# A change to a kernel

A Trainium2 kernel in Tile. Each change is traced through the code before it is run; then its result is given, and at the end why.

## The inputs

From the reference program:

~~~python
kernel_name = 'mk_conv_preact_d2_conv_nchw48_bc757a'
def setup_inputs(seed: int = 0):
    np.random.seed(seed)
    _w = jnp.asarray
    def _rec_inputs():
        import jax
        import jax.numpy as jnp
        _gk = jax.random.key(seed)
        x = -0.0004039 + 1 * jax.random.normal(jax.random.fold_in(_gk, 1), (32, 48, 64, 128), jnp.float32)
        return x
    x = _rec_inputs()
    def _L0_conv_setup():
        import jax, jax.numpy as jnp
        import numpy as np
        B, C, H, W = (32, 48, 64, 128)
        K = 5
        def _conv1d(x, w, b):
            y = jax.lax.conv_general_dilated(x, w, window_strides=(1,), padding=[(2, 2)], dimension_numbers=('NCH', 'OIH', 'NCH'))
            return y + b[None, :, None]
        key = jax.random.key(seed)
        ks = jax.random.split(key, 7)
        s = 0.02
        return {'x': jax.random.normal(ks[0], (B, C, H, W), dtype=jnp.float32), 'down_w': jax.random.normal(ks[1], (C, C, K), dtype=jnp.float32) * s, 'down_b': jax.random.normal(ks[2], (C,), dtype=jnp.float32) * s, 'right_w': jax.random.normal(ks[3], (C, C, K), dtype=jnp.float32) * s, 'right_b': jax.random.normal(ks[4], (C,), dtype=jnp.float32) * s, 'left_w': jax.random.normal(ks[5], (C, C, K), dtype=jnp.float32) * s, 'left_b': jax.random.normal(ks[6], (C,), dtype=jnp.float32) * s}
    _L0_conv_all = _L0_conv_setup()
    _L0_conv_in = {k: v for k, v in _L0_conv_all.items() if k in ('down_w', 'down_b', 'right_w', 'right_b', 'left_w', 'left_b', )}
    del _L0_conv_all
    def _L1_conv_setup():
        import jax, jax.numpy as jnp
        import numpy as np
        B, C, H, W = (32, 48, 64, 128)
        K = 5
        def _conv1d(x, w, b):
            y = jax.lax.conv_general_dilated(x, w, window_strides=(1,), padding=[(2, 2)], dimension_numbers=('NCH', 'OIH', 'NCH'))
            return y + b[None, :, None]
        key = jax.random.key(seed)
        ks = jax.random.split(key, 7)
        s = 0.02
        return {'x': jax.random.normal(ks[0], (B, C, H, W), dtype=jnp.float32), 'down_w': jax.random.normal(ks[1], (C, C, K), dtype=jnp.float32) * s, 'down_b': jax.random.normal(ks[2], (C,), dtype=jnp.float32) * s, 'right_w': jax.random.normal(ks[3], (C, C, K), dtype=jnp.float32) * s, 'right_b': jax.random.normal(ks[4], (C,), dtype=jnp.float32) * s, 'left_w': jax.random.normal(ks[5], (C, C, K), dtype=jnp.float32) * s, 'left_b': jax.random.normal(ks[6], (C,), dtype=jnp.float32) * s}
    _L1_conv_all = _L1_conv_setup()
    _L1_conv_in = {k: v for k, v in _L1_conv_all.items() if k in ('down_w', 'down_b', 'right_w', 'right_b', 'left_w', 'left_b', )}
    del _L1_conv_all
    return {
        "x": x,
        "L0_conv_down_w": _L0_conv_in["down_w"],
        "L0_conv_down_b": _L0_conv_in["down_b"],
        "L0_conv_right_w": _L0_conv_in["right_w"],
        "L0_conv_right_b": _L0_conv_in["right_b"],
        "L0_conv_left_w": _L0_conv_in["left_w"],
        "L0_conv_left_b": _L0_conv_in["left_b"],
        "L1_conv_down_w": _L1_conv_in["down_w"],
        "L1_conv_down_b": _L1_conv_in["down_b"],
        "L1_conv_right_w": _L1_conv_in["right_w"],
        "L1_conv_right_b": _L1_conv_in["right_b"],
        "L1_conv_left_w": _L1_conv_in["left_w"],
        "L1_conv_left_b": _L1_conv_in["left_b"],
    }
~~~

## The kernel

This version passes the check below. Parts that the changes do not touch are left out, as marked.

~~~python
from contextlib import ExitStack
import concourse.bass as bass
import concourse.tile as tile
from concourse import mybir
from concourse._compat import with_exitstack
F32 = mybir.dt.float32
AF = mybir.ActivationFunctionType
ALU = mybir.AluOpType
C = 48
ODD = 64
P = ODD + C
TAPS = 5
GROUPS = 16
GN_EPS = 1e-5
SIDES = (slice(0, C), slice(ODD, ODD + C))
GB = 8
E8 = 8
FULL = 128
NG = E8 * C // FULL
NQ = 4
LOAD = 16
DOWN, RIGHT, LEFT = range(3)
PIECES = (
    (0, 0, 48, 0, 0),
    (1, 0, 48, 0, 48),
    (2, 0, 32, 0, 96),
    (2, 32, 48, 1, 0),
    (3, 0, 48, 1, 16),
# ... lines 29 to 49 left out
    for e, c0, c1, i, p0 in PIECES:
# ... lines 51 to 56 left out
        at, to, n = mine[0]
# ... lines 58 to 66 left out
PHASES = (
# ... lines 68 to 80 left out
JOINED = (8, 9)
# ... lines 82 to 91 left out
):
    nc = tc.nc
    B, _, H, W = x.shape
    NK = W // E8
    NH = H // E8
    KQ = NK // NQ
    WQ = W // NQ
    N = NK * GB
    RUN = KQ * GB
    LINE = E8 * RUN
    UNIT = NH * LINE
    SLOT = 2 * NG * UNIT
    HALF = H // 2
    NGRP = B // GB
    BN = 512
    CHANNEL = H * W * GB
    PAD = 1024
    WEIGHTS = NG * NG * FULL
    PR = C * H // FULL
    NBN = PR * W // BN
# ... lines 112 to 114 left out
    stat_pool = ctx.enter_context(tc.tile_pool(name="stat", bufs=1))
    dram = ctx.enter_context(tc.tile_pool(name="dram", bufs=1, space=bass.MemoryType.DRAM))
    ps_step = ctx.enter_context(
        tc.tile_pool(name="ps_step", bufs=1, space=bass.MemoryType.PSUM)
    )
    ps_rows = ctx.enter_context(
        tc.tile_pool(name="ps_rows", bufs=1, space=bass.MemoryType.PSUM)
    )
    ps_stat = ctx.enter_context(
        tc.tile_pool(name="ps_stat", bufs=1, space=bass.MemoryType.PSUM)
    )
    def const(shape, name):
        return cpool.tile(shape, F32, tag=name, name=name)
    arena = const([FULL, 3 * SLOT + 4 * UNIT], "arena")
    slot = [arena[:, i * SLOT : (i + 1) * SLOT] for i in range(3)]
    stage = arena[:, 3 * SLOT :].rearrange("p (i n) -> p i n", i=4)
    early = const([FULL, 3 * WEIGHTS + NG * N + BN], "early")
# ... lines 132 to 138 left out
    mask_x = const([FULL, FULL], "mask_x")
    maskp = const([FULL, NG, FULL], "maskp")
# ... lines 141 to 145 left out
    junk = early[:, 3 * WEIGHTS + NG * N :]
# ... lines 147 to 151 left out
    source = [
# ... lines 153 to 164 left out
    taps = [
        [dram.tile([C, TAPS, C], F32, tag=f"taps{i}{j}", name=f"taps{i}{j}") for j in range(3)]
        for i in range(2)
    ]
    spill = [
        dram.tile([2 * NG, FULL, UNIT], F32, tag=f"spill{i}", name=f"spill{i}")
        for i in range(4)
    ]
    HELD = (2, 1, 0)
    held = {
        (j, half): dram.tile([NG, FULL, UNIT], F32, tag=f"held{j}{half}", name=f"held{j}{half}")
        for j in HELD
        for half in range(2)
    }
    def by_row(t, e, h0, h1):
        t = t.rearrange("c (i q a e n) -> e a c i q n", i=E8, q=NQ, a=NH, e=E8)[e, h0 // E8]
        t = t[:, h0 % E8 : h0 % E8 + h1 - h0]
        return t.rearrange("c i q n -> c (i q) n")
    def whole_row(t, e, h0, h1):
        t = t.rearrange("c (i a e n) -> e a c i n", i=E8, a=NH, e=E8)[e, h0 // E8]
        return t[:, h0 % E8 : h0 % E8 + h1 - h0]
    def x_by_row(t, e, h0, h1):
        t = t.rearrange("(i q) c (a e n) -> e a c i q n", i=E8, a=NH, e=E8)[e, h0 // E8]
# ... lines 188 to 198 stand in the diff
        t = t[q].rearrange("a (i c) (e n) -> e c (a i) n", i=E8, e=E8)
        return t[e, :, h0:h1]
    def by_unit(t, o, j):
        at = [(o * FULL, 0, FULL)]
        if o == NG - 1:
            at = [(6 * C, 0, 2 * C), (5 * C + C // 3, 2 * C, FULL)]
        t = t[j].rearrange("a m n -> m a n")
        return [(t[r : r + p1 - p0], p0, p1) for r, p0, p1 in at]
    def by_line(t):
        return t.rearrange("p (a n) -> p a n", a=NH)
    def x_put(t, r):
        t = t.rearrange("(i q) c (a n) -> i (c a) q n", i=E8, a=NH)[r % E8]
        return t.rearrange("(p r) q n -> r p q n", r=PR // E8)[r // E8]
    def by_col(t, e, j):
        return t.rearrange("c (i q n) -> i q c n", i=E8, q=NQ)[e, j]
    def part_of_rows(t, e, j):
        return t.rearrange("c (i m q n) -> i q c m n", i=E8, q=NQ, n=RUN)[e, j]
    def dma(dst, src, queue=None):
        (queue or nc.sync).dma_start(dst, src)
# ... lines 218 to 235 left out
    coeffs = {}
# ... lines 237 to 244 left out
        for c0, c1, i, p0, at, to, n in WEIGHT_RUNS:
# ... lines 246 to 264 left out
        for e, c0, c1, o, p0 in PIECES:
# ... lines 266 to 268 left out
    def make_masks():
        blocks(mask_x.rearrange("p (g n) -> p g n", g=GROUPS), E8)
        each = mask_in[:, 0]
        blocks(each.rearrange("p (g n) -> p g n", g=GROUPS), C // GROUPS)
        for e, c0, c1, o, p0 in PIECES:
            nc.gpsimd.tensor_copy(maskp[:, o, p0 : p0 + c1 - c0], each[:, c0:c1])
# ... lines 275 to 283 left out
    def stat_tile(shape, name, key):
        return stat_pool.tile(shape, F32, tag=name, name=f"{name}_{key}")
# ... lines 286 to 289 left out
        key = f"r{pair}"
        mv = stat_tile([FULL, NG, 2, GB, 2], "mv_r", key)
        for s, one in enumerate(stats):
            yield from one(mv[:, :, s], slack)
        mv = mv.rearrange("p o s b t -> p o (s b) t")
        mean_p, var_p = mv[:, :, :, 0], mv[:, :, :, 1]
        ps = ps_stat.tile([FULL, 2 * NG + 2, n], F32, tag="ps_stat", name=f"ps_{key}")
        mean, var = ps[:, 2 : 2 + NG], ps[:, 2 + NG :]
# ... lines 298 to 304 left out
        dev, mean_s, var_s, std = (
            half.rearrange("p (g b) -> p g b", g=NG)
            for t in (stats[1].sum, stats[1].dev2)
            for half in t.rearrange("p (t i) q -> t p (i q)", t=2)
        )
# ... lines 310 to 321 left out
        for _ in range(slack):
# ... lines 323 to 333 left out
        for _ in range(slack):
            yield
        scale, offset = (
            stat_pool.tile([FULL, NG, n], F32, tag=f"{t}{key}", name=f"{t}{key}")
            for t in ("scale", "offset")
        )
# ... lines 340 to 350 left out
    def scaling(key, layer, g, averages, slack=0):
        yield from averages(key, slack)
        mean_p, var_p = averages.result
# ... lines 354 to 356 left out
        ps = ps_stat.tile([FULL, 2 + 2 * NG, GB], F32, tag="ps_stat", name=f"ps_{key}")
        both = ps[:, 2:].rearrange("p (o t) b -> p o t b", t=2)
        var, mean = both[:, :, 0], both[:, :, 1]
# ... lines 360 to 366 left out
        scale, offset = (
            stat_pool.tile(
                [FULL, NG, GB], F32, tag=f"{t}{layer}{g % 2}", name=f"{t}{layer}{g}"
            )
            for t in ("scale", "offset")
        )
        coeffs[layer, g] = scale, offset
        dev = spare[:, 0:1]
        if not slack:
            far = ps[:, 1:2]
# ... lines 377 to 384 left out
            r0 = small("std")
# ... lines 386 to 399 left out
        pool.tensor_tensor(dev, dev, var_p, ALU.add)
        yield
        for _ in range(slack):
# ... lines 403 to 405 left out
        var_s = small("var")
        nc.vector.tensor_scalar(var_s, var, GN_EPS, None, ALU.add)
        nc.vector.tensor_copy(mean_s, mean)
        std = small("std")
        nc.scalar.activation(std, var_s, AF.Sqrt)
        yield
        yield
        for _ in range(slack):
            yield
        r0 = std
        nc.vector.reciprocal(r0, std)
        t0 = spare
        pool.tensor_tensor(t0, var_s, r0, ALU.mult)
        pool.tensor_tensor(t0, t0, r0, ALU.mult)
        yield
        pool.tensor_scalar(t0, t0, -0.5, 1.5, ALU.mult, ALU.add)
# ... lines 422 to 427 stand in the diff
            self.mv = stat_tile([FULL, 1, GB, 2], "mv_x", key)
            if nv:
                self.st = stat_tile([FULL, nv, NBN * 6], "bn", key)
            if nv < GB:
                self.sum, self.neg, self.dev2 = (
                    stat_tile([FULL, GB, NBN], f"{n}_x", key)[:, nv:] for n in ("sum", "neg", "dev2")
                )
        def take(self, i, nat, b):
            for n in range(nat.shape[-1] // BN):
                at = slice(6 * (i + n), 6 * (i + n + 1))
                nc.vector.bn_stats(self.st[:, b, at], nat[:, b, n * BN : (n + 1) * BN])
        def aggregate(self, b):
            nc.vector.bn_aggr(self.mv[:, 0, b], self.st[:, b])
        def take_others(self, i, nat):
            k = nat.shape[-1] // BN
            for square in (False, True):
                for b in range(self.nv, GB):
                    for n in range(k):
                        at = b - self.nv, slice(i + n, i + n + 1)
                        piece = nat[:, b, n * BN : (n + 1) * BN]
                        if square:
                            nc.scalar.activation(
                                junk,
                                piece,
                                AF.Square,
                                bias=self.neg[:, at[0], at[1]],
                                accum_out=self.dev2[:, at[0], at[1]],
                            )
                        else:
                            nc.scalar.activation(
                                junk,
                                piece,
                                AF.Identity,
                                accum_out=self.sum[:, at[0], at[1]],
                            )
                if not square:
                    at = slice(i, i + k)
                    nc.scalar.mul(self.neg[:, :, at], self.sum[:, :, at], -1.0 / BN)
        def __call__(self, key, slack):
            mv = self.mv
            pool = nc.gpsimd if slack else nc.vector
            yield
            if self.nv < GB:
                n = GB - self.nv
                mean = stat_tile([FULL, GB], "mean_x", key)[:, 0:n]
                nc.vector.tensor_reduce(mean, self.sum, mybir.AxisListType.X, ALU.add)
                nc.vector.tensor_scalar(mean, mean, 1.0 / (NBN * BN), None, ALU.mult)
                nc.vector.tensor_copy(mv[:, 0, self.nv :, 0], mean)
                yield
                dev = self.neg
                pool.tensor_tensor(
                    dev, dev, mean.unsqueeze(2).to_broadcast([FULL, n, NBN]), ALU.add
                )
                pool.tensor_tensor(dev, dev, dev, ALU.mult)
                yield
                pool.tensor_scalar(self.dev2, self.dev2, 1.0 / BN, None, ALU.mult)
                pool.tensor_tensor(dev, dev, self.dev2, ALU.add)
                for _ in range(slack):
                    yield
                var = stat_tile([FULL, GB], "var_x", key)[:, 0:n]
                nc.vector.tensor_reduce(var, dev, mybir.AxisListType.X, ALU.add)
# ... lines 489 to 494 stand in the diff
        def take(self, j, g, nat, b):
            view = nat.rearrange("p (n b) -> p b n", b=GB)
            nc.vector.bn_stats(self.st[:, g * GB + b, 6 * j : 6 * (j + 1)], view[:, b])
        def __call__(self, mv, slack):
            for g in range(NG):
                for b in range(GB):
                    nc.vector.bn_aggr(mv[:, g, b], self.st[:, g * GB + b])
                yield
    class ResultStatsA:
        def __init__(self, key):
            self.key = key
            self.sum, self.neg, self.dev2 = (
                stat_tile([FULL, NG * GB, NQ], n, key) for n in ("sum", "neg", "dev2")
            )
        def take(self, j, g, nat):
            n = UNIT // GB
            view = nat.rearrange("p (n b) -> p b n", b=GB)
            at = slice(g * GB, (g + 1) * GB)
            for b in range(GB):
                i = g * GB + b
                nc.scalar.activation(
                    junk[:, 0:n], view[:, b], AF.Identity, accum_out=self.sum[:, i, j : j + 1]
                )
            nc.scalar.mul(self.neg[:, at, j], self.sum[:, at, j], -1.0 / n)
            for b in range(GB):
                i = g * GB + b
                nc.scalar.activation(
                    junk[:, 0:n],
                    view[:, b],
                    AF.Square,
                    bias=self.neg[:, i, j : j + 1],
                    accum_out=self.dev2[:, i, j : j + 1],
                )
        def __call__(self, mv, slack):
            n = UNIT // GB
            pool = nc.gpsimd
            mean, var = mv[:, :, :, 0], mv[:, :, :, 1]
            sums = stat_tile([FULL, 2, NG, GB], "sums_r", self.key)
            flat = sums[:, 0].rearrange("p g b -> p (g b)")
# ... lines 534 to 537 left out
            dev = self.neg
# ... lines 539 to 547 left out
            flat = sums[:, 1].rearrange("p g b -> p (g b)")
            nc.vector.tensor_reduce(flat, dev, mybir.AxisListType.X, ALU.add)
            nc.vector.tensor_scalar(var, sums[:, 1], 1.0 / NQ, None, ALU.mult)
            yield
    def flat(b):
        return x[b].rearrange("c h w -> (c h w)").rearrange("(p m) -> p m", p=FULL)
    def take_in(g, r0, nat):
        n = nat.shape[-1] // W
        src = x[g * GB : (g + 1) * GB].rearrange("b c h w -> b (c h w)")
        src = src.rearrange("b (p m) -> p b m", p=FULL)
        dma(nat, src[:, :, r0 * W : (r0 + n) * W])
    def permute(nat, r0, perm, engines):
        rows = perm.shape[-1] // (W * GB)
        src = nat.rearrange("p b (r q k e) -> p r q e k b", q=NQ, k=KQ, e=E8)
        dst = perm.rearrange("p (r q e k b) -> p r q e k b", r=rows, q=NQ, e=E8, b=GB)
        for i in range(rows * NQ):
            r, q = divmod(i, NQ)
            eng = engines[i * len(engines) // (rows * NQ)]
            copy = eng.copy if eng is nc.scalar else eng.tensor_copy
            copy(dst[:, r, q], src[:, r0 + r, q])
    def put_out(g, r, perm):
# ... lines 569 to 578 stand in the diff
        first = k
        while first in JOINED:
            first -= 1
        since = k - first
        turned = (since + 1) // 2 % 2 if h < HALF else since % 2
        c = h % HALF // E8
        return HALF // E8 - 1 - c if turned else c
    def rows_at(k, h0, h1):
        places = sorted(place(k, h) for h in range(h0, h1, E8))
        at = places[0] * E8 + h0 % E8
        assert h0 // HALF == (h1 - 1) // HALF and places[-1] - places[0] == len(places) - 1
        return row_views(k)[h0 // HALF][:, :, at : at + h1 - h0]
    def row(k, h):
        return rows_at(k, h, h + 1)[:, :, 0]
    def move_rows(k, h0, h1, to_dram):
        _, layer, g = PHASES[k]
        t = (ups if to_dram else source)[layer][g]
        for h in range(h0, h1, E8):
            end = min(h1, h + E8)
            view = rows_at(k, h, end)
            for o in range(NG):
                for e, c0, c1, p0 in pieces(o):
                    here = view[p0 : p0 + c1 - c0, o]
                    if to_dram and (layer, g) in WHOLE:
                        dma(whole_row(t, e, h, end)[c0:c1], here)
                        continue
                    here = here.rearrange("p h (q n) -> p (h q) n", q=NQ)
# ... lines 606 to 612 stand in the diff
        if turned:
            for h in range(h0, h1, E8):
                take_rows(k, h, h + E8, o)
            return
        view = rows_at(k, h0, h1)
        for e, c0, c1, p0 in pieces(o):
            here = view[p0 : p0 + c1 - c0, o]
            for q in range(NQ):
                dma(
                    here[:, :, q * RUN : (q + 1) * RUN],
                    by_quarter(source[layer][g], e, h0, h1, q)[c0:c1],
                )
    def scale_rows(k, h0, h1, groups=range(NG)):
        _, layer, g = PHASES[k]
        scale, offset = coeffs[layer, g]
        view = rows_at(k, h0, h1).rearrange("p o h (k b) -> p o b (h k)", b=GB)
        for o in groups:
            for b in range(GB):
                args = view[:, o, b], scale[:, o, b : b + 1], offset[:, o, b : b + 1]
                nc.scalar.activation(
                    args[0], args[0], AF.Identity, bias=args[2], scale=args[1]
                )
    def scale_at_once(k, h0, h1, eng, o0=0, o1=NG):
        _, layer, g = PHASES[k]
        view = rows_at(k, h0, h1)[:, o0:o1]
        view = view.rearrange("p o h (k b) -> p o (h k) b", b=GB)
        for t, op in zip(coeffs[layer, g], (ALU.mult, ALU.add)):
            t = t[:, o0:o1].unsqueeze(2).to_broadcast([FULL, o1 - o0, (h1 - h0) * NK, GB])
            eng.tensor_tensor(view, view, t, op)
# ... lines 642 to 644 left out
    def load_unit(k, j, i):
        _, layer, pair = PHASES[k]
# ... lines 647 to 649 left out
        for e, c0, c1, p0 in pieces(o):
            here = unit[p0 : p0 + c1 - c0]
# ... lines 652 to 655 left out
    def spill_unit(k, i, back):
        _, layer, pair = PHASES[k]
        o, half = UNITS[i]
        here, there = quarter(k, 0)[:, half, o], spill[2 * layer + pair][i]
# ... lines 660 to 664 left out
        _, layer, pair = PHASES[k]
# ... lines 666 to 677 left out
    def add_residual(k, j, i, nat, eng=nc.gpsimd):
# ... lines 679 to 682 left out
        _, layer, pair = PHASES[k]
        o, half = UNITS[i]
        for there, p0, p1 in by_unit(source[1][2 * pair + half], o, j):
# ... lines 686 to 692 left out
        src = by_image(quarter(k, j)[:, half, o])
# ... lines 694 to 703 left out
        for n, (e, c0, c1, p0) in enumerate(pieces(o)):
# ... lines 705 to 712 left out
        src = held[j, half].rearrange("o p (a b n) -> (o p a) b n", a=NH, b=GB)
        for n, c0, c1, g, p0 in PIECES:
# ... lines 715 to 717 left out
    def step(key, weights, b_at, src, inp, dst, whole, part, turn=lambda t: t):
        ps = [
            ps_step.tile([FULL, 2 * N], F32, tag=f"step{o}", name=f"step{o}_{key}")
            for o in range(NG)
        ]
# ... lines 723 to 746 left out
        _, layer, g = PHASES[k]
# ... lines 748 to 766 left out
        _, layer, g = PHASES[ku]
# ... lines 768 to 790 left out
        _, layer, pair = PHASES[k]
# ... lines 792 to 811 left out
    def scans(k):
        if PHASES[k][0] == "rows":
# ... lines 814 to 816 left out
            end = last.rearrange("p (o n) -> p o n", o=NG)
# ... lines 818 to 830 left out
    def at(t, fn, *args):
        agenda.append((t, len(agenda), fn, args))
    def spread(t, gen, every):
        def go(t):
            if next(gen, "end") != "end":
                at(t + every, go, t + every)
                agenda.sort(key=lambda a: a[:2])
        at(t, go, t)
    def plan_input(g, times, work, lag, nats, perms):
        stats = InputStats(f"x{g}", 0)
        rows = nats[0].shape[-1] // W
        ahead, pieces_of = len(nats), rows * W // BN
        per = rows * W * GB // perms[0].shape[-1]
        for j, t in enumerate(times):
            nat = nats[j % ahead]
            if g > 1:
                at(t - 5.5, take_in, g, rows * j, nat)
            for i in range(per):
                perm, r = perms[i % len(perms)], i * rows // per
                at(t + i * work / per, permute, nat, r, perm, [nc.gpsimd])
                at(t + i * work / per + 4, put_out, g, rows * j + r, perm)
            at(t + lag, stats.take_others, pieces_of * j, nat)
            if g == 1 and j + ahead < len(times):
                at(t + 7, take_in, g, rows * (j + ahead), nat)
        t += work + lag + (0, 2, 4, 4)[g]
        spread(t, scaling(f"x{g}", 0, g, stats, 0), 1)
    def plan_rows(k, t0, prev):
        layer = PHASES[k][1]
        down, up = (2 if k in JOINED else 1), (2 if k + 1 in JOINED else 1)
        t_up = t0 + down * (H - 1)
        if k == 1:
            ahead, scaled = (-34, -18, -3, 12), (-12, -2, 17, 33)
        elif prev == "cols":
            ahead, scaled = (-28, -12, 4, 20), (-13, 3, 19, 35)
        else:
            ahead, scaled = (-54, -43, 0, 11), (-22, -8, 16, 30)
            if not PHASES[k][1]:
                ahead, scaled = (-36, -26, 0, 11), (-18, -8, 16, 30)
        if k in JOINED:
            for i in range(H // E8):
                h, t = i * E8, t0 + 2 * i * E8
                for o in range(NG):
                    at(t - 34 + 2 * o, take_rows, k, h, h + E8, o)
                at(t - 17, scale_rows, k, h, h + E8)
        elif k:
            for i in range(4):
                if PHASES[k][1]:
                    for o in range(NG):
                        t = t0 + ahead[i] - 2 + 3 * o
                        at(t, take_rows, k, i * LOAD, (i + 1) * LOAD, o)
                else:
                    at(t0 + ahead[i], move_rows, k, i * LOAD, (i + 1) * LOAD, False)
                at(t0 + scaled[i], scale_rows, k, i * LOAD, (i + 1) * LOAD)
        following = PHASES[k + 1][0] == "cols"
        for i in range(H // E8):
            h0 = H - E8 * (i + 1)
            t = t_up + up * (H - 1 - h0)
# ... lines 888 to 900 left out
    def plan_cols(k, t0, prev):
        _, layer, pair = PHASES[k]
        n = 2 * NG
        after = prev == "cols"
        for i in range(n):
            early = 30 if after else 58 if k - 1 in JOINED else 54
# ... lines 907 to 913 left out
        end = left + W - 1
# ... lines 915 to 923 left out
        stats = None
        if layer == 0:
            stats = ResultStatsV(f"r{2 * pair}"), ResultStatsA(f"r{2 * pair + 1}")
        tiles = [stage[:, i] for i in range(4)]
# ... lines 928 to 962 left out
        if layer and not final:
            todo = [(j, half, e) for j in HELD for half in range(2) for e in range(E8)]
            for n, what in enumerate(todo):
                at(end + 63 + 1.9 * n, let_result, *what)
        if final:
            at(end + 4, last_results, k)
    def last_tiles(k):
        s = slot[slots(k)[2]].rearrange("p (i n) -> p i n", i=2 * NG)
        return [s[:, i] for i in range(2 * NG)]
    def last_results(k):
        for i, nat in enumerate(last_tiles(k)):
            perm = (*(stage[:, n] for n in range(4)), *spare_tiles)[i]
            add_residual(k, 0, i, nat, nc.vector)
            permute_unit(k, 0, i, perm, (nc.scalar, nc.gpsimd, nc.vector))
            store_result(k, 0, i, perm)
    starts, end = [], 0
    for k, (kind, *_) in enumerate(PHASES):
        n = (H if kind == "rows" else W) - 1
        starts.append(end - 2 * n if k in JOINED else end)
        end = starts[-1] + (2 if k in JOINED else 1) * n + (2 if k + 1 in JOINED else 1) * n
    for k, (kind, layer, _) in enumerate(PHASES):
        (plan_rows if kind == "rows" else plan_cols)(k, starts[k], PHASES[k - 1][0])
# ... lines 985 to 992 stand in the diff
    times = [starts[2] + 7 + 15 * j for j in range(6)]
    plan_input(3, times, 6, 1, nats, tiles[2:4])
    def more_weights(key, layer, way):
        load_weights(key, layer, way)
    at(starts[1] + 20, load_row_masks)
    at(starts[1] + 40, spread_row_masks)
    at(starts[3] + 50, more_weights, "right", 0, RIGHT)
    at(starts[3] + 54, more_weights, "left", 0, LEFT)
    at(starts[5] + 70, more_weights, "down1", 1, DOWN)
    at(starts[6] + 50, more_weights, "right", 1, RIGHT)
    at(starts[6] + 54, more_weights, "left", 1, LEFT)
    def first_group():
        def aside(dst, src):
            dma(dst, src, nc.scalar)
# ... lines 1007 to 1029 stand in the diff
            for j in range(TAPS):
                d, si = divmod(TAPS - 1 - j, 2)
                to = kernel[0:C, j * C : (j + 1) * C]
                dma(to, w[SIDES[si], 0, DOWN, d, SIDES[0]], nc.scalar if j % 2 else nc.sync)
            dma(kernel[0:C, TAPS * C :], bias[0:C].rearrange("c l k -> c (l k)"), nc.scalar)
        def make_ident():
            nc.vector.memset(shift[:, 0 : 2 * (span + FULL)], 0.0)
            for s, (p0, p1) in enumerate(SETS):
                at = s * (span + FULL)
                whole, part = shift[:, at : at + span], shift[:, at + span : at + span + FULL]
                for t, base in ((whole, start), (part, 2 * C - C // 3)):
                    nc.gpsimd.affine_select(
                        t,
                        t,
                        pattern=[[1, t.shape[-1]]],
                        compare_op=ALU.not_equal,
                        fill=1.0,
                        base=p0 - base,
                        channel_multiplier=-1,
                    )
                other = slice(ODD, FULL) if p0 == 0 else slice(0, ODD)
                nc.gpsimd.memset(shift[other, at : at + span + FULL], 0.0)
                nc.gpsimd.memset(part[:, 0 : 2 * C], 0.0)
            for s, (p0, p1) in enumerate(SETS):
                at = s * (span + FULL)
                nc.gpsimd.affine_select(
# ... lines 1056 to 1060 left out
                    base=p1 - 1,
                    channel_multiplier=-1,
                )
        def place_kernel(i):
            ps = ps_rows.tile([FULL, BN], F32, tag=f"rows{i}", name=f"rows{i}")
            todo = [(selects(PIECES[0]), zeros, slice(0, NG * FULL + 6))]
            for piece in PIECES:
                e, c0, c1, o, p0 = piece
                if o == i:
                    m = selects(piece)
                    for run in WEIGHT_RUNS:
                        if run[0:4] == (c0, c1, i, p0):
                            _, _, _, _, at, to, n = run
                            todo.append((m, kernel[:, at : at + n], slice(to, to + n)))
                    tail = slice(NG * FULL, NG * FULL + 6)
                    todo.append((m, kernel[:, TAPS * C :], tail))
            for j, (lhs, rhs, to) in enumerate(todo):
# ... lines 1078 to 1110 stand in the diff
            nc.scalar.copy(
                row_views(0)[0][:, o, s * four : (s + 1) * four],
# ... lines 1113 to 1176 stand in the diff
        while agenda and agenda[0][0] <= t:
            _, _, fn, args = agenda.pop(0)
            in_order(fn, *args)
    for k in range(len(PHASES)):
        for units, one in scans(k):
            catch_up(done)
            in_order(one)
            done += units
    catch_up(float("inf"))
_WAYS = ("down", "right", "left")
def _weights(np, inputs):
    w = np.zeros((P, 2, 3, 3, P), np.float32)
    b = np.zeros((P, 2, 3), np.float32)
    for layer in range(2):
        for way, name in enumerate(_WAYS):
            taps = np.asarray(inputs[f"L{layer}_conv_{name}_w"]).transpose(2, 1, 0)
            bias = np.asarray(inputs[f"L{layer}_conv_{name}_b"])
            for so in range(2):
                b[SIDES[so], layer, way] = bias
# ... lines 1196 to 1207 left out
def kernel(**inputs):
# ... lines 1209 to 1216 left out
        nc.dram_tensor(name, a.shape, mybir.dt.from_np(a.dtype), kind="ExternalInput").ap()
        for name, a in arrays.items()
    ]
    args.append(nc.dram_tensor("out_0", x.shape, F32, kind="ExternalOutput").ap())
# ... lines 1221 to 1224 left out
~~~

## The check

Each version is built for the chip and then run in the instruction-level simulator with its race detector on. The run must end, and the outputs must be finite and agree with the reference within bounds. A version can fail by a data race, a semaphore race, a deadlock, NaN or inf, wrong values, a read of memory that it has not written, or a refusal by the build. The simulator fills memory that was never written with NaN and refuses most reads of bytes that still belong to an earlier tile. Tile gives a tile its slot at its first write; tiles of one tag take their slots in the order in which the code first writes them, while other ready work may be reordered; a deadlock over slots is found when the kernel is built.

## Change 1, to the kernel above

~~~diff
--- before.py
+++ after.py
@@ -188,11 +188,6 @@
         return t[:, h0 % E8 : h0 % E8 + h1 - h0].rearrange("c i q n -> c (i q) n")
     def x_by_col(t, e, j):
         return t[e * NQ + j]
-    def natural_row(t, e, h0, h1):
-        return t.rearrange("c h q (e n) -> e c (h q) n", e=E8)[e, :, h0 * NQ : h1 * NQ]
-    def natural_put(t, r):
-        t = t.rearrange("c (a i) q n -> i (c a) (q n)", i=E8)[r % E8]
-        return t.rearrange("(p r) n -> r p n", r=PR // E8)[r // E8]
     def natural_col(t, e, j):
         return t.rearrange("c (a i) q n -> i q c a n", i=E8)[e, j]
     def by_quarter(t, e, h0, h1, q):
@@ -422,6 +417,39 @@
         pool.tensor_tensor(scale, r0, t0, ALU.mult)
         pool.tensor_tensor(offset, mean_s, scale, ALU.mult)
         pool.tensor_scalar(offset, offset, -1.0, None, ALU.mult)
+    def first_scaling(stats, masks, masks_out):
+        key = "x0"
+        mean_p, var_p = stats.mv[:, :, 0], stats.mv[:, :, 1]
+        ps = ps_stat.tile([FULL, 2 + 2 * NG, GB], F32, tag="ps_stat", name=f"ps_{key}")
+        var, mean = ps[:, 2 : 2 + NG], ps[:, 2 + NG :]
+        dev, r0 = (stat_tile([FULL, NG, GB], n, key) for n in ("dev", "std"))
+        dev = dev[0:P, 0]
+        def over_sets(to, weights, rhs):
+            for s, side in enumerate(SIDES):
+                nc.tensor.matmul(to, weights[side], rhs[side], start=s == 0, stop=s == 1)
+        over_sets(ps[0:P, 0], masks, mean_p)
+        for o in range(NG):
+            over_sets(mean[:, o], masks_out[:, o], mean_p)
+        scale, offset = (
+            stat_pool.tile([FULL, NG, GB], F32, tag=f"{t}00", name=f"{t}00")
+            for t in ("scale", "offset")
+        )
+        coeffs[0, 0] = scale, offset
+        far = ps[0:P, 1]
+        nc.vector.tensor_tensor(far, mean_p, ps[0:P, 0], ALU.subtract)
+        nc.vector.tensor_tensor(dev, mean_p, ps[0:P, 0], ALU.subtract)
+        nc.vector.tensor_tensor(far, far, dev, ALU.mult)
+        nc.vector.tensor_tensor(dev, far, var_p, ALU.add)
+        for o in range(NG):
+            over_sets(var[:, o], masks_out[:, o], dev)
+        nc.vector.tensor_scalar(var, var, GN_EPS, None, ALU.add)
+        nc.scalar.activation(r0, var, AF.Sqrt)
+        nc.vector.reciprocal(r0, r0)
+        nc.vector.tensor_tensor(var, var, r0, ALU.mult)
+        nc.vector.tensor_tensor(var, var, r0, ALU.mult)
+        nc.vector.tensor_scalar(var, var, -0.5, 1.5, ALU.mult, ALU.add)
+        nc.vector.tensor_tensor(scale, var, r0, ALU.mult)
+        nc.vector.scalar_tensor_tensor(offset, mean, -1.0, scale, ALU.mult, ALU.mult)
     class InputStats:
         def __init__(self, key, nv):
             self.nv = nv
@@ -489,6 +517,46 @@
                 nc.vector.tensor_scalar(mv[:, 0, self.nv :, 1], var, 1.0 / NBN, None, ALU.mult)
                 yield
             self.result = mv[:, :, :, 0], mv[:, :, :, 1]
+    class FirstStats:
+        def __init__(self, n):
+            key = "x0"
+            self.mv = stat_tile([FULL, 1, GB, 2], "mv_x", key)[0:P, 0]
+            self.nv = 6
+            self.st = stat_tile([FULL, self.nv, n * 6], "bn", key)[0:P]
+            part, neg = (stat_tile([FULL, GB, NBN], f"{t}_x", key) for t in ("sum", "neg"))
+            part, neg = (t.rearrange("p b n -> p (b n)")[0:P] for t in (part, neg))
+            m = (GB - self.nv) * n
+            self.part = part[:, 0 : 3 * m].rearrange("p (b i t) -> p b i t", i=n, t=3)
+            self.neg = neg[:, 0:m].rearrange("p (b i) -> p b i", i=n)
+            nc.vector.memset(self.part[:, :, :, 0], float(BN))
+        def take(self, i, nat):
+            for b in range(self.nv):
+                nc.vector.bn_stats(self.st[:, b, 6 * i : 6 * (i + 1)], nat[0:P, b])
+        def take_others(self, i, nat):
+            others = range(GB - self.nv)
+            for b in others:
+                nc.scalar.activation(
+                    junk[0:P],
+                    nat[0:P, self.nv + b],
+                    AF.Identity,
+                    scale=1.0 / BN,
+                    accum_out=self.part[:, b, i, 1:2],
+                )
+            nc.scalar.mul(self.neg[:, :, i], self.part[:, :, i, 1], -1.0)
+            for b in others:
+                nc.scalar.activation(
+                    junk[0:P],
+                    nat[0:P, self.nv + b],
+                    AF.Square,
+                    bias=self.neg[:, b, i : i + 1],
+                    accum_out=self.part[:, b, i, 2:3],
+                )
+        def aggregate(self):
+            for b in range(GB):
+                st = self.st[:, b] if b < self.nv else self.part[:, b - self.nv]
+                if b >= self.nv:
+                    st = st.rearrange("p i t -> p (i t)")
+                nc.vector.bn_aggr(self.mv[:, b], st)
     class ResultStatsV:
         def __init__(self, key):
             self.st = stat_tile([FULL, NG * GB, NQ * 6], "bn", key)
@@ -569,10 +637,7 @@
         n = perm.shape[-1] // (W * GB)
         for i in range(n):
             one = perm[:, i * W * GB : (i + 1) * W * GB]
-            if g:
-                dma(x_put(source[0][g], r + i), one.rearrange("p (q n) -> p q n", q=NQ))
-            else:
-                dma(natural_put(source[0][g], r + i), one)
+            dma(x_put(source[0][g], r + i), one.rearrange("p (q n) -> p q n", q=NQ))
     def row_views(k):
         return [slot[i].rearrange("p (o h n) -> p o h n", o=NG, h=HALF) for i in slots(k)]
     def place(k, h):
@@ -606,7 +671,7 @@
                     if to_dram:
                         dma(by_row(t, e, h, end)[c0:c1], here)
                     else:
-                        dma(here, (x_by_row if g else natural_row)(t, e, h, end)[c0:c1])
+                        dma(here, x_by_row(t, e, h, end)[c0:c1])
     def take_rows(k, h0, h1, o):
         _, layer, g = PHASES[k]
         turned = h1 - h0 > E8 and place(k, h0) > place(k, h0 + E8)
@@ -985,8 +1050,8 @@
     def wide_nat(i0, n):
         return arena[:, i0 : i0 + GB * n * W].rearrange("p (b m) -> p b m", b=GB)
     tiles = [stage[:, i] for i in range(4)]
-    nats1 = [wide_nat(2 * SLOT + i * UNIT * 2, 4) for i in range(4)]
-    plan_input(1, [starts[0] + 44 + 7.5 * j for j in range(6)], 5, 1, nats1, tiles[2:4])
+    nats1 = [wide_nat(2 * SLOT + i * UNIT * 2, 4) for i in (1, 2, 0, 3)]
+    plan_input(1, [starts[0] + 48 + 7.5 * j for j in range(6)], 5, 1, nats1, tiles[2:4])
     nats = [wide_nat(3 * SLOT, 4)]
     times = [starts[1] + 7 + 15 * j for j in range(6)]
     plan_input(2, times, 6, 1, nats, tiles[2:4])
@@ -1007,23 +1072,29 @@
         shift = wt["left"].rearrange("p i n -> p (i n)")
         start = 7 * C // 3
         span = 2 * FULL + start - C // 3 - ODD
-        SETS = ((0, C), (ODD, ODD + C))
+        SETS = tuple((side.start, side.stop) for side in SIDES)
         def selects(piece, s=0):
             e, c0, c1, o, p0 = piece
             at = s * (span + FULL)
             at += span if c0 and p0 else start - p0 + c0
             return shift[:, at : at + FULL]
-        rows = PR // 2
         four = E8 // 2
         n = W * GB
-        parts = [wide_nat(SLOT + i * SLOT, rows) for i in range(2)]
-        top = wide_nat(3 * SLOT, four)
-        turned = stage[:, 2:4].rearrange("p i n -> p (i n)").rearrange("p (r n) -> p r n", n=n)
-        stats = InputStats("x0", GB)
+        chunks = H // E8
+        slot1, slot2, wide = SLOT, 2 * SLOT, four * n
+        nats = [wide_nat(slot2 + i * wide, four) for i in range(3)]
+        nats += [wide_nat(slot1 + i * wide, four) for i in range(3)]
+        nats += [nats[2], nats[1]]
+        def whole(at):
+            return arena[:, at : at + wide].rearrange("p (r n) -> p r n", n=n)
+        ways = [whole(at) for at in (3 * SLOT, 3 * SLOT + wide, slot2)]
+        turned = [ways[i] for i in (0, 1, 2, 0, 1, 2, 1, 0)]
+        stats = FirstStats(chunks)
         free = WEIGHTS + 2 * n
         zeros = early[:, free : free + NG * FULL + 6]
         free += NG * FULL + 6
         kernel = early[:, free : free + TAPS * C + 6]
+        masks, masks_out = mask_x[:, 0:P], maskp
         def load_kernel():
             nc.vector.memset(kernel, 0.0)
             nc.vector.memset(zeros, 0.0)
@@ -1078,33 +1149,16 @@
                 nc.tensor.matmul(ps[:, to], lhs, rhs, start=j == 0, stop=j == len(todo) - 1)
             nc.scalar.copy(wt["down0"][:, i], ps[:, 0 : NG * FULL])
             nc.scalar.copy(bd[:, i].rearrange("p l k -> p (l k)"), ps[:, NG * FULL :][:, 0:6])
-        free = [
-            row_views(0)[0][:, o, h : h + 8].rearrange("p h n -> p (h n)")
-            for h in (8, 16, 24)
-            for o in range(NG)
-        ]
-        free += [early[:, WEIGHTS + i * n : WEIGHTS + (i + 1) * n] for i in range(2)]
-        free += [turned[:, r] for r in range(four)]
-        order = [*range(0, 4), *range(8, 12), *range(4, 8), *range(16, 20)]
-        order += [*range(12, 16), *range(20, 24)]
-        free += [top.rearrange("p b m -> p (b m)")[:, r * n : (r + 1) * n] for r in range(four)]
-        tiles = free + free[3:]
-        put = [0]
-        def put_rows(*engines):
-            for eng in engines:
-                r, perm = order[put[0]], tiles[put[0]]
-                put[0] += 1
-                permute(parts[r // rows], r % rows, perm, (eng,))
-                put_out(0, r, perm)
         def rows_by_product(s, o):
             ps = ps_rows.tile([FULL, four * N], F32, tag=f"rows{o}", name=f"rows{o}_{s}")
-            src = turned.rearrange("p r (q e n) -> p e r q n", q=NQ, e=E8)
+            src = turned[0].rearrange("p r (q e n) -> p e r q n", q=NQ, e=E8)
             mine = [piece for piece in PIECES if piece[3] == o]
+            p0, p1 = SETS[s]
             for i, piece in enumerate(mine):
                 nc.tensor.matmul(
                     ps.rearrange("p (r q n) -> p r q n", r=four, q=NQ),
-                    selects(piece, s),
-                    src[:, piece[0]],
+                    selects(piece, s)[p0:p1],
+                    src[p0:p1, piece[0]],
                     start=i == 0,
                     stop=i == len(mine) - 1,
                 )
@@ -1113,64 +1167,102 @@
                 ps.rearrange("p (r n) -> p r n", n=N),
             )
         pool, act = nc.gpsimd, nc.scalar
-        def scale_shared(h0, h1):
-            scale_rows(0, h0, h1, range(1))
-            for o in range(1, NG):
-                scale_at_once(0, h0, h1, pool, o, o + 1)
+        src = x[0:GB].rearrange("b c h w -> c b (h w)")
+        def load(i):
+            for s, (p0, p1) in enumerate(SETS):
+                at = (i * E8 + s * four) * W
+                queue = act if i == 0 and s else nc.sync
+                dma(nats[i][p0:p1], src[:, :, at : at + four * W], queue)
+        def turn(i, *engines):
+            for r in range(four):
+                engine = engines[r % len(engines)]
+                permute(nats[i][0:P], r, turned[i][0:P, r], (engine,))
+        def move(i):
+            parts = turned[i].rearrange("p r (q e n) -> p e r q n", q=NQ, e=E8)
+            for s, (p0, p1) in enumerate(SETS):
+                h = i * E8 + s * four
+                view = rows_at(0, h, h + four)
+                for e, c0, c1, o, q0 in PIECES:
+                    here = view[q0 : q0 + c1 - c0, o]
+                    dma(
+                        here.rearrange("p h (q n) -> p h q n", q=NQ),
+                        parts[p0 + c0 : p0 + c1, e],
+                    )
+        def put(i):
+            for s, (p0, p1) in enumerate(SETS):
+                h = i * E8 + s * four
+                to = source[0][0][:, h : h + four]
+                dma(to.rearrange("c h q n -> c h (q n)"), turned[i][p0:p1])
+        load(0)
         load_kernel()
-        src = x[0:GB].rearrange("b c h w -> c b (h w)")
-        queues = (nc.sync, nc.scalar)
-        here = [src[:, :, s * four * W : (s + 1) * four * W] for s in range(2)]
-        for s, (p0, p1) in enumerate(SETS):
-            dma(top[p0:p1], here[s], queues[s])
-        for s, (p0, p1) in enumerate(SETS):
-            dma(top[p1 : p0 + ODD], here[s][0 : ODD - C], queues[s])
-        for i in range(2):
-            for b in range(GB):
-                dma(parts[i][:, b], flat(b)[:, i * rows * W : (i + 1) * rows * W])
+        dma(masks[0:P], mask, nc.scalar)
+        for i in range(1, 6):
+            load(i)
         nc.vector.memset(junk[:, BN - 1 :], 0.0)
         nc.scalar.activation(junk[:, BN - 1 :], junk[:, BN - 1 :], AF.Sqrt)
         make_ident()
-        for r in range(four):
-            permute(top, r, turned[:, r], ((pool, act)[r % 2],))
-        for o in range(NG):
-            rows_by_product(0, o)
-        make_masks()
-        for b in range(GB):
-            stats.take(0, parts[0], b)
-        for o in range(NG):
-            put_rows(pool, act)
-            rows_by_product(1, o)
-        for o in range(NG):
-            put_rows(pool, act)
-            place_kernel(o)
-        for b in range(GB):
-            stats.take(NBN // 2, parts[1], b)
-            stats.aggregate(b)
-        put_rows(act, pool, act)
-        for _ in scaling("x0", 0, 0, stats):
-            pass
+        place_kernel(0)
+        turn(0, pool, act)
+        place_kernel(1)
+        place_kernel(2)
+        stats.take(0, nats[0])
+        stats.take_others(0, nats[0])
+        turn(1, pool)
+        stats.take(1, nats[1])
+        stats.take_others(1, nats[1])
+        rows_by_product(0, 0)
+        turn(2, pool, act)
+        stats.take(2, nats[2])
+        stats.take_others(2, nats[2])
+        load(6)
+        load(7)
+        rows_by_product(0, 1)
+        for i in range(3, 6):
+            stats.take(i, nats[i])
+            stats.take_others(i, nats[i])
+            for j in ((2, 3), (4,), (5,))[i - 3]:
+                rows_by_product(*divmod(j, NG))
+        for e, c0, c1, o, q0 in PIECES:
+            pool.tensor_copy(masks_out[0:P, o, q0 : q0 + c1 - c0], masks[0:P, c0:c1])
+        for i in range(6, chunks):
+            stats.take(i, nats[i])
+            stats.take_others(i, nats[i])
+        move(1)
+        put(0)
+        stats.aggregate()
+        first_scaling(stats, masks, masks_out)
         scale_at_once(0, 0, 2, nc.vector)
         scale_at_once(0, 2, 4, nc.vector)
-        put_rows(pool, act, pool)
-        move_rows(0, 8, 12, False)
-        put_rows(pool, act, pool, act, pool, act)
-        scale_shared(8, 12)
-        for h in (12, 16, 20, 24, 32, 40, 48, 56):
-            end = h + (four if h < 24 else E8)
-            move_rows(0, h, end, False)
-            if h < 40:
-                scale_shared(h, end)
+        scale_rows(0, 8, 16)
+        put(1)
+        move(2)
+        put(2)
+        turn(3, pool)
+        turn(4, pool)
+        move(3)
+        put(3)
+        turn(5, pool)
+        turn(7, pool)
+        move(4)
+        put(4)
+        turn(6, pool)
+        for i in (5, 6):
+            move(i)
+            put(i)
         take_in(1, 0, nats1[0])
+        move(7)
+        take_in(1, four, nats1[1])
+        put(7)
     in_order(first_group)
-    for h in (4, 6):
-        for o in range(NG):
-            at(starts[0] + h - 3, scale_at_once, 0, h, h + 2, nc.vector, o, o + 1)
-    at(starts[0] + 10, scale_rows, 0, 40, 48)
-    for j in range(1, 4):
-        at(starts[0] + 22 + j, take_in, 1, 4 * j, nats1[j])
-    at(starts[0] + 26, scale_at_once, 0, 48, 56, nc.gpsimd)
-    at(starts[0] + 33, scale_at_once, 0, 56, 64, nc.gpsimd)
+    for i in range(2 * NG):
+        j, o = divmod(i, NG)
+        h = E8 // 2 + 2 * j
+        at(starts[0] + i, scale_at_once, 0, h, h + 2, nc.vector, o, o + 1)
+    at(starts[0] + 12, make_masks)
+    for i in range(2, H // E8):
+        at(starts[0] + E8 * i - 11, scale_rows, 0, E8 * i, E8 * (i + 1))
+    for j in (2, 3):
+        at(starts[0] + 25 + 4 * j, take_in, 1, 4 * j, nats1[j])
     agenda.sort(key=lambda a: a[:2])
     done = 0
     def catch_up(t):
~~~

### Trace

1. Hunks in order.
 - `natural_row` and `natural_put` go.
 - `first_scaling` is new: tag `ps_stat`, stat tags `dev` and `std`, coefficients `scale00`/`offset00`.
 - `FirstStats` is new: tags `mv_x`, `bn`, `sum_x`, `neg_x`.
 - `put_out` and `move_rows` lose the group 0 branch.
 - `nats1` is reordered to (1, 2, 0, 3). The times of `plan_input(1, ...)` move from `starts[0] + 44` to `starts[0] + 48`.
 - `first_group` now loads eight chunks on partitions 0:48 and 64:112. It permutes them into three `ways`, then does `move` and `put`. `rows_by_product` contracts over `p0:p1` only.
 - The agenda entries for scaling, `make_masks` and `take_in` change.

2. Sizes. NK=16, N=128, RUN=32, UNIT=8·256=2048, SLOT=12288, PR=24, NBN=6. A wide buffer is 4·1024=4096 floats. The stage starts at 36864 and ends at 45056.

3. Buffer reuse.
 - `nats[0..2]` sit at 24576, 28672 and 32768, and `nats[3..5]` at 12288, 16384 and 20480. `nats[6]` is 32768 and `nats[7]` is 28672.
 - `load(6)` follows `turn(2)` and `stats.take_others(2, ...)`. `load(7)` follows the reads of chunk 1.
 - `ways` are 36864, 40960 and 24576. `turned[2]` overwrites `nats[0]` after `turn(0)` and the chunk 0 statistics.
 - `turn(3)` follows `put(0)`, `turn(4)` follows `put(1)`, `turn(5)` follows `put(2)`, `turn(7)` follows `put(3)` and `turn(6)` follows `put(4)`.
 - `move(4)` writes the second half view. If that is slot 1, then `nats[3..5]` have already been turned. `slots` is not printed.
 - No value is overwritten early in the printed order.

4. Are the statistics right? `self.part` uses 3·16=48 floats of the 8·6=48 in `sum_x`. Each triple is count 512, mean (by `scale=1.0 / BN`) and sum of squared deviations. `bn_aggr` gets 24 values, or 48 from `bn_stats`. The triples agree in form with the (count, mean, count·variance) layout, so this closes arithmetically.

5. Operands of `first_scaling`. `far` takes SBUF `mean_p` and PSUM `ps[0:P, 0]`, so one PSUM input. `var` times `r0`, `far` times `dev`, and `mean` with `scale` also have one each. The Trainium skill's PSUM page permits one PSUM tensor input per VectorE instruction. Newton's step gives r0·(1.5−0.5·var·r0²), and the offset is −mean·scale. Legal and right.

6. `over_sets` issues K=48 matmuls at partitions 0 and 64 into one address of one bank. Are these different row tiles? Their start partitions are 0 and 64. The skill's PSUM page says that two TensorE writes from different row tiles into one bank × quadrant collide if concurrent, and queue order alone does not prevent that. Nothing printed separates the two matmuls. Whether the detector models it is unknown, so this stays a possible B.

7. Partitions 48:64. `load` writes only `nats[i][p0:p1]`, that is 0:48 and 64:112. `turn` reads `nats[i][0:P]` with P=112, and so do `bn_stats(..., nat[0:P, b])` and both activations. The removed lines `dma(top[p1 : p0 + ODD], ...)` used to fill that gap for `top`, and no new line does. This is the first group, and no printed line writes arena partitions 48:64 before it. So `turn(0, pool, act)` reads 16 partitions that were never written.

8. Does that gap reach an output? `rows_by_product` slices `[p0:p1]`, `move` takes `p0 + c0 : p0 + c1`, `put` takes `[p0:p1]`, and `over_sets` takes `rhs[side]`. The NaN stays in lanes nobody uses. The result would survive, but the reads of unwritten bytes remain.

9. Agenda of phase 0. Rows 4-5 are scaled at t=0..2 and rows 6-7 at 3..5. Chunk 2 comes at 5 and chunk 7 at 45, before row 56. `nats1[2]` (24576) is filled at t=33 and `nats1[3]` (36864) at 37, after chunks 5 and 7 left those bytes. These are in time.

10. Group 1 input with the new times. In `plan_input`, rows=4 and per=4·1024/2048=2. For the first trip j=0, t=48: puts at 52 and 54.5. For a middle trip j=3, t=70.5: puts at 74.5 and 77. For the last trip j=5, t=85.5: `put_out` for rows 20-21 at 89.5, and for rows 22-23 at 85.5+2.5+4=92.0.

11. Who reads them? `starts[1]` is 63+63=126, as 1 is not in `JOINED`. For k=1, `ahead` begins with -34, so `move_rows(1, 0, 16, False)` is at 126−34=92. PHASES is not printed. The k==1 case in `plan_rows`, and groups 2 and 3 being planned from `starts[1]` and `starts[2]`, indicate that phase 1 is the layer 0 rows of group 1.

12. The tie at 92. The key is `a[:2]`, time then `len(agenda)` at insertion. The loop calling `plan_rows` stands before `plan_input(1, ...)`, so `move_rows` has the smaller index and is popped first. With the old 44 the last put was at 88, ahead of it.

13. Do the bytes overlap? `x_put` with r=22 gives i=6 and (c a)=3p+2. Channel 1 with a=0 is 8=3·2+2, which is row h=6. `move_rows` over 0..16 reads every channel of h=6. So `source[0][1]` is read there before the only printed line that writes it. Tile follows program order, and would make the later write wait for the read. On a chip, whatever those bytes held would go through scaling and the convolution into the output.

14. Weighing. Two unwritten reads are fixed by program order: partitions 48:64 in the first group (met first, though harmless to the result), and rows 22-23 of group 1 in DRAM, which corrupt real data. The row-tile collision is only possible. The forecast is failure by reading memory never written, with NaN as its other possible face.

Verdict before the run: it reads memory that it has not written, or goes out of bounds (chance of passing: 14 in 100).

### Result

The version read memory that it had not written, or went out of bounds.

~~~text
RuntimeError: Attempt to read data for sbuf tensor arena_72 (id: 6) accessed memory that's partially uninitialized
~~~

## Trying a fix

Step 7 found it: `arena_72` is the arena, "partially uninitialized" its partitions 48:64, skipped by `load` and read through `[0:P]`. A repair must fill that gap with finite values. Steps 10 to 13 show the same slip in DRAM, so the last `put_out` is moved ahead of 92.

~~~diff
--- before.py
+++ after.py
@@ -1052,5 +1052,5 @@
     tiles = [stage[:, i] for i in range(4)]
     nats1 = [wide_nat(2 * SLOT + i * UNIT * 2, 4) for i in (1, 2, 0, 3)]
-    plan_input(1, [starts[0] + 48 + 7.5 * j for j in range(6)], 5, 1, nats1, tiles[2:4])
+    plan_input(1, [starts[0] + 47 + 7.5 * j for j in range(6)], 5, 1, nats1, tiles[2:4])
     nats = [wide_nat(3 * SLOT, 4)]
     times = [starts[1] + 7 + 15 * j for j in range(6)]
@@ -1174,4 +1174,6 @@
                 queue = act if i == 0 and s else nc.sync
                 dma(nats[i][p0:p1], src[:, :, at : at + four * W], queue)
+                if not s:
+                    dma(nats[i][p1:ODD], src[0 : ODD - p1, :, at : at + four * W], queue)
         def turn(i, *engines):
             for r in range(four):
~~~

Every chunk now has finite data on all of 0:P, and the gap lanes reach no output. The last `put_out` falls at 91, before `move_rows` at 92, while `take_in` at 33 and 37 still precedes its readers. Eight more DMAs and the earlier puts need no space. What remains is the two-row-tile matmuls of `over_sets`, the three-value triples given to `bn_aggr`, and left-out lines; passing is likelier than not. Chance of passing: 72 in 100.

The patched version failed with a data race.

~~~text
PsumBankConflict: PSUM bank conflict (core 0): PE WRITE(ps_x0_446) and the earlier PE WRITE(ps_x0_446) both use PSUM bank 6, partitions 0-31, and nothing orders them: the earlier instruction is PE instruction #59 and engine PE is only synchronized with PE instructions through #58. PSUM collision: two Tensor Engine matmuls from different row tiles (stationary operands at SBUF partitions 0 and 64, tiling mode 64x128) write the same PSUM bank quadrant (partitions 0-111 and 0-111) without ordering. The PE array runs different row tiles of one tiling mode concurrently; on trn2 this is NRT error 1004 (PSUM_COLLISION) at 4 or more fp32 columns per matmul and silently wrong sums at 1-2 columns. Order the two with a semaphore wait, or put them on different banks. (neuron-cc's scheduler fences such pairs, in a pass concourse does not run; Tile serializes the accesses to each PSUM bank.)
[cut]
~~~

### A second try, on top of the first

The message no longer names `arena_72`; a fault that the first one hid now shows, which step 6 held possible. In `over_sets` the loop over `SIDES` issues two matmuls of K=48, with operands at partitions 0 and 64, into one address. The first call goes to `ps[0:P, 0]`, which is the message's partitions 0-111 of `ps_x0_446` in bank 6. PE #59 waits for PE only through #58, so queue order alone separates #59 from its successor. The text is cut. A repair has to avoid two row tiles. One matmul over 0:P does so for all three callers, provided that mask rows 48:64 are zero; their values in `mask` are not printed, so they are cleared before the sides are loaded. In `rows_by_product` each accumulation stays in one row tile.

~~~diff
--- before.py
+++ after.py
@@ -426,6 +426,5 @@
         dev = dev[0:P, 0]
         def over_sets(to, weights, rhs):
-            for s, side in enumerate(SIDES):
-                nc.tensor.matmul(to, weights[side], rhs[side], start=s == 0, stop=s == 1)
+            nc.tensor.matmul(to, weights[0:P], rhs[0:P], start=True, stop=True)
         over_sets(ps[0:P, 0], masks, mean_p)
         for o in range(NG):
@@ -1198,5 +1197,7 @@
         load(0)
         load_kernel()
-        dma(masks[0:P], mask, nc.scalar)
+        nc.vector.memset(masks[0:P], 0.0)
+        for side in SIDES:
+            dma(masks[side], mask[side], nc.scalar)
         for i in range(1, 6):
             load(i)
~~~

Each result of `over_sets` now comes from one matmul of K=112 starting at partition 0, so no pair of row tiles is left there. Rows 48:64 of the weights are zero, and `mean_p` and `dev` are finite in those lanes, so they add nothing. No space is added. Risks are the shape of `mask`, which is likely P by P, the form of the triples in `bn_aggr`, and a fault later in the run; passing is the likelier end. Chance of passing: 77 in 100.

The patched version passed the check.

The run confirms that the patched version passes the check; it was not run on a chip. The conflict is cured at its source. Given up are the split contraction in `over_sets` and one unit of the later `plan_input` times. No run tested that shift alone.

Three readings need correcting. "A repair must fill that gap with finite values" is too strong for the first refusal: operands narrowed to the two loaded ranges would not read the gap either. "PE #59 waits for PE only through #58" is wrong: #59 is the earlier write. "A repair has to avoid two row tiles" is too strong: the message also offers a wait or different banks.

## Why change 1 failed

The first refusal is for bytes with no writer. Before the change, two DMAs into `top[p1 : p0 + ODD]` filled the gaps, and the statistics read `parts`, loaded on all partitions. By the code, a chip would keep whatever the gap held in lanes that no output uses, so in the failing version this read concerns only the checker. The patched `over_sets` contracts 0:P, so there the gap must be finite.

The second fault follows another rule. The Trainium skill's PSUM page says that different row tiles may not write one bank and quadrant at once, and that software must order them. Tile gives two TensorE instructions that write one tile one directly after the other only queue order. A pair that forms one accumulation is no exception. In a chip this can end in error 1004 or in silently wrong sums. Before the change, group 0 went through `scaling`, and `first_scaling` with its split contraction did not exist.

The trace in hindsight. The forecast was right. Step 7 decided the first result, and step 8 correctly confined the damage to unused lanes. Step 6's doubt proved a fault: the check does model two row tiles, and reported them once the gap was filled. Step 14 therefore weighed it too low.

Step 11 rests on the left-out `PHASES`. The tie recounts: 85.5 + 2.5 + 4 = 92 and 126 − 34 = 92, with `plan_rows` inserted first. The patched version moves the last put to 91, ahead of the read. How the tie alone would end is not run. The pass bears out step 4's triples only within the check's bounds.

To carry over. When loads are narrowed to two partition ranges with a gap, check every later operand spanning both, such as `[0:P]`, for a writer of the gap in each buffer, even if no result uses those lanes. When a contraction is split over the same two ranges, check that its matmuls do not write one PSUM bank and quadrant from different row tiles with only queue order between them.
